# A change to a kernel

A Trainium2 kernel in raw Bass. Each change is traced through the code before it is run; then its result is given, and at the end why.

## The inputs

The reference program's inputs, by name, type and shape:

~~~text
x: float32 [16, 64, 512]
ctx_4096: float32 [16, 64, 512]
pos_BxS2: int32 [16, 64]
mask_BxSxS2_ik0: int32 [16, 64, 64]
L0_xattn_Wq: float32 [64, 64]
L0_xattn_bq: float32 [64]
L0_xattn_Wk: float32 [64, 64]
L0_xattn_bk: float32 [64]
L0_xattn_Wv: float32 [64, 64]
L0_xattn_bv: float32 [64]
L0_xattn_Wo: float32 [64, 64]
L0_xattn_bo: float32 [64]
L0_ffn_gate_w: float32 [512, 8]
L0_ffn_expert_w: float32 [8, 512, 512]
L1_ffn_gate_w: float32 [512, 8]
L1_ffn_up_w: float32 [512, 1024]
L1_ffn_down_w: float32 [1024, 512]
L1_ffn_fc1_w: float32 [512, 256]
L1_ffn_fc2_w: float32 [256, 512]
L1_ffn_expert_w: float32 [256, 256]
L1_ffn_ln_gamma: float32 [512]
L1_ffn_ln_beta: float32 [512]
L2_xattn_Wq: float32 [512, 4096]
L2_xattn_Wk: float32 [512, 1024]
L2_xattn_Wv: float32 [512, 1024]
L2_xattn_Wo: float32 [4096, 512]
L2_ffn_weight: float32 [512, 512]
L2_ffn_bias: float32 [512]
L2_ffn_centroids: float32 [64, 512]
L2_ffn_assignments: int32 [512]
L3_xattn_Wq: float32 [512, 512]
L3_xattn_bq: float32 [512]
L3_xattn_Wk: float32 [512, 512]
L3_xattn_bk: float32 [512]
L3_xattn_Wv: float32 [512, 512]
L3_xattn_bv: float32 [512]
L3_xattn_interference: float32 [16, 4, 4]
L3_xattn_amp: float32 [1]
L3_xattn_Wo: float32 [512, 512]
L3_xattn_bo: float32 [512]
L3_ffn_c1_w: float32 [16, 512]
L3_ffn_c2_w: float32 [1792, 16]
L3_ffn_w1: float32 [1792, 512]
L3_ffn_w2t: float32 [1792, 512]
~~~

## The kernel

This version passes the check below. Parts that the changes do not touch are left out, as marked.

~~~python
from contextlib import ExitStack
import numpy as np
import concourse.bass as bass
from concourse import mybir
F32 = mybir.dt.float32
F32R = mybir.dt.float32r
I32 = mybir.dt.int32
U32 = mybir.dt.uint32
ALU = mybir.AluOpType
ACT = mybir.ActivationFunctionType
AX = mybir.AxisListType.X
P = 128
B, S, D = 16, 64, 512
NT = B * S // P
DC = D // P
# ... lines 16 to 126 left out
class Machine:
    def __init__(self, nc, ctx, dram, out):
# ... lines 129 to 132 left out
        self.bank = ctx.enter_context(nc.psum_tensor("banks", [P, 8, 512], F32))
# ... lines 134 to 137 left out
        self.turned, self.xt_done = self.sem("turned"), self.sem("xt_done")
# ... lines 139 to 151 left out
    def use(self, name, words, split=0):
# ... lines 153 to 206 left out
def stay_busy(m, pe, b, n):
    for _ in range(n):
        mm(pe, m.bank[:, b, 0:256], m.const("ident"), m.A[:, CONST:CONST + 256])
# ... lines 210 to 215 left out
def attn0(m):
    f, A, bank, dram = m.f, m.A, m.bank, m.dram
# ... lines 218 to 265 left out
    def tensor(pe):
# ... lines 267 to 300 left out
        stay_busy(m, pe, 4, 10)
# ... lines 302 to 486 left out
def ffn0(m):
    f, r, A, bank, dram = m.f, m.r, m.A, m.bank, m.dram
# ... lines 489 to 505 left out
    x_done = m.sem("ffn0_x")
# ... lines 507 to 545 left out
    def vector(v):
        v.wait_ge(*start)
        m.scale(v, 1, XN)
        for t in range(NT):
            v.wait_ge(*m.xt_done(t + 1))
# ... lines 551 to 576 left out
        v.wait_ge(*wrep_done(1))
        for e in range(E0):
            for t in range(NT):
                v.wait_ge(*expert_mm(e * NT + t + 1))
                x = f(X + t * D, D)
                v.scalar_tensor_tensor(x, bank[:, t, :], f(WREP + e * NT + t, 1), x, ALU.mult, ALU.add).then_inc(x_done.sem, 1)
                if e == E0 - 1:
                    v.wait_ge(*x_done(e * NT + t + 1))
                    m.moments(v, 2, t)
    def scalar(act):
        act.wait_ge(*start)
        for t in range(NT):
            act.wait_ge(*m.turned(t + 1))
            act.activation(xs[0][:, :, t * P:(t + 1) * P], bank[:, t % 4, :].rearrange("p (c n) -> p c n", c=DC),
                           ACT.Copy).then_inc(m.xt_done.sem, 1)
        act.wait_ge(*gate_in(16))
        act.activation(r(GS, 32), f(GATE, 32), ACT.Copy).then_inc(ghi.sem, 1)
        def high(e):
            act.wait_ge(*expert_in[e % 3](16 * (e // 3 + 1)))
            if e >= 2:
                act.wait_ge(*expert_mm((e - 1) * NT))
            if e == 1:
                act.wait_ge(*gate_mm(2))
            act.activation(r(EXS + e % 2 * 2 * LOT, LOT), f(STAGED + e % 3 * LOT, LOT), ACT.Copy).then_inc(ehi.sem, 1)
        high(0)
        gate_rows(m, act, gate_mm, 0, rows_done, XN)
        act.wait_ge(*gap_done(1))
        act.activation(f(TMP, NT), f(TMP, NT), ACT.Exp).then_inc(frac_done.sem, 1)
        for e in range(1, E0):
            high(e)
    def pool(g):
        g.wait_ge(*start)
        for e in range(E0):
            g.wait_ge(*ehi(e + 1))
            g.tensor_tensor(r(EXS + e % 2 * 2 * LOT + LOT, LOT), f(STAGED + e % 3 * LOT, LOT),
                            r(EXS + e % 2 * 2 * LOT, LOT).bitcast(F32), ALU.subtract).then_inc(elo.sem, 1)
        m.rsqrt(g, 2)
    m.end = x_done(E0 * NT)
    m.measured = 2
    return tensor, vector, scalar, pool, sync
UP, DOWN, UPH, DOWNH = R + 12288, R + 16384, R + 20480, R + 24576
LAT, PROD1, MH, ML = R + 9216, R + 32768, R + 28672, R + 30720
NL, NU1 = LAT1 // P, INT1 // P
GATEH, GATEL, LOG1, TOP1, RW1, NMAX1, KSUM1 = (W0 + x for x in (0, 32, 64, 128, 192, 200, 208))
def attn1(m):
    f, A, bank, dram = m.f, m.A, m.bank, m.dram
    XN, KE, KV, KET = R, R + 4096, R + 8192, R + 24576
    NMAX, KSUM = NMAX1, KSUM1
    EXT, FC2, FC1T, GATE, MIXF = LAT, LAT + 512, LAT + 1536, LAT + 2560, LAT
    m.use("linear", 33856)
    ups = [m.buf(f"up1_{n}", at, DC * INT1, F32R) for n, at in (("hi", UPH), ("lo", UP))]
    downs = [m.buf(f"down1_{n}", at, NU1 * D, F32R) for n, at in (("hi", DOWNH), ("lo", DOWN))]
    mixs = [m.buf(f"latent1_{n}", at, DC * D, F32R) for n, at in (("hi", MH), ("lo", ML))]
    gates = [m.buf(f"gate1_{n}", at, DC * E0, F32R) for n, at in (("hi", GATEH), ("lo", GATEL))]
    f1_in, lat_in = m.sem("ffn1_in", 16), m.sem("latent1_in", 16)
    prod_mm, prod_out, mix_mm, mix_out, mix_hi, mix_lo = (
        m.sem(f"latent1_{n}", k) for n, k in (("prod_mm", NL), ("prod", NL), ("mix_mm", DC), ("mix", DC), ("mix_hi", DC),
                                              ("mix_lo", DC)))
    gate_hi, gate_lo, up_hi, up_lo, down_hi, down_lo = (
        m.sem(f"ffn1_{n}", k) for n, k in (("gate_hi", 1), ("gate_lo", 1), ("up_hi", 4), ("up_lo", 4), ("down_hi", 4),
                                           ("down_lo", 4)))
    m.w1 = ups, downs, mixs, gates
    m.w1_ready = mix_lo, gate_lo, up_lo, down_lo
    nmax_done, ke_done, ket_mm, ket_out, kv_mm, kv_done = (
        m.sem(f"attn1_{n}", NT) for n in ("nmax", "ke", "ket_mm", "ket", "kv_mm", "kv"))
    nbias_done, xe_done, sums_mm, rsum_done = (
        m.sem(f"attn1_{n}", k) for n, k in (("nbias", 1), ("xe", NT), ("sums_mm", 1), ("rsum", 1)))
    wide_mm, q_done, o_mm, x_done = (m.sem(f"attn1_{n}", NT) for n in ("wide_mm", "q", "o_mm", "x"))
    start = m.end
    def sync(sp):
        sp.wait_ge(*start)
# ... lines 648 to 653 stand in the diff
            for k in range(NL):
                s = mm(pe, bank[:, 6 + j, :], f(EXT + k * LAT1 + j * P, P), f(FC2 + k * D, D), k, NL)
            s.then_inc(prod_mm.sem, 1)
        for t in range(NT):
            pe.wait_ge(*ke_done(t + 1))
            if t >= 2:
                pe.wait_ge(*ket_out(t - 1))
            turn4(m, pe, t % 2, f(KE + t * D, D)).then_inc(ket_mm.sem, 1)
        pe.wait_ge(*m.ct_in(16))
        pe.wait_ge(*ket_out(NT))
        for t in range(NT):
            if t >= 2:
                pe.wait_ge(*kv_done(t - 1))
            for c in range(DC):
                s = mm(pe, bank[:, 2 + t % 2, 0:P], f(KET + c * N + t * P, P), f(CT + c * N + t * P, P), c, DC)
            s.then_inc(kv_mm.sem, 1)
        for t in range(NT):
            at = CONST + CONST_AT["selw"][0] + P - 16 - 16 * (t % 2)
            pe.wait_ge(*xe_done(t + 1))
            s = mm(pe, bank[t // 2 * 32:t // 2 * 32 + 32, 4, :], A[:, at:at + 32], f(XN + t * D, D), t % 2, 2)
        s.then_inc(sums_mm.sem, 1)
        pe.wait_ge(*rsum_done(1))
        def widen(t):
            at = CONST + CONST_AT["selt"][0] + t * P
            if t >= 2:
                pe.wait_ge(*q_done(t - 1))
            mm(pe, bank[:, t % 2, :], A[:, at:at + P], f(KE, D)).then_inc(wide_mm.sem, 1)
        def mix(c, k):
            if k == 0 and c >= 2:
                pe.wait_ge(*mix_out(c - 1))
            s = mm(pe, bank[:, 5 - c % 2, :], f(FC1T + k * D + c * P, P), f(PROD1 + k * D, D), k, NL)
            if k == NL - 1:
                s.then_inc(mix_mm.sem, 1)
        widen(0)
        pe.wait_ge(*kv_done(NT))
        pe.wait_ge(*prod_out(NL))
        for t in range(NT):
            if t + 1 < NT:
                widen(t + 1)
            pe.wait_ge(*q_done(t + 1))
            if t >= 2:
                pe.wait_ge(*x_done(t - 1))
            mm(pe, bank[:, 6 + t % 2, :], f(KV + t * P, P), f(XN + t * D, D)).then_inc(o_mm.sem, 1)
            mix(t // NL, t % NL)
    def vector(v):
        v.wait_ge(*start)
        for t in range(NT):
            v.tensor_reduce(f(NMAX + t, 1), f(C + t * D, D), axis=AX, op=ALU.max, negate=True).then_inc(nmax_done.sem, 1)
        v.wait_ge(*ke_done(NT))
        m.own(v, v.reciprocal(f(KSUM, NT), f(KSUM, NT)))
        v.wait_ge(*m.rstd_done(2 * 2 + 2))
        m.own(v, v.tensor_tensor(f(NBIAS, NT), f(MEAN, 2 * NT, NT, 2)[:, :, 0], f(RSTD, NT), ALU.mult))
        v.tensor_scalar(f(NBIAS, NT), f(NBIAS, NT), -1.0, None, ALU.mult).then_inc(nbias_done.sem, 1)
        for t in range(NT):
            v.wait_ge(*kv_mm(t + 1))
            v.scalar_tensor_tensor(f(KV + t * P, P), bank[:, 2 + t % 2, 0:P], f(KSUM + t, 1), m.const("block8"),
                                   ALU.mult, ALU.mult).then_inc(kv_done.sem, 1)
        v.wait_ge(*sums_mm(1))
        v.reciprocal(f(KE, D), bank[:, 4, :]).then_inc(rsum_done.sem, 1)
        def query(t):
            v.wait_ge(*wide_mm(t + 1))
            xq = f(XN + t * D, D)
            v.tensor_tensor(xq, xq, bank[:, t % 2, :], ALU.mult).then_inc(q_done.sem, 1)
        query(0)
        for t in range(NT):
            if t + 1 < NT:
                query(t + 1)
            v.wait_ge(*o_mm(t + 1))
            x = f(X + t * D, D)
            v.tensor_tensor(x, bank[:, 6 + t % 2, :], x, ALU.add).then_inc(x_done.sem, 1)
            v.wait_ge(*x_done(t + 1))
# ... lines 725 to 776 left out
def ffn1(m):
    f, bank, dram = m.f, m.bank, m.dram
# ... lines 779 to 857 left out
    def vector(v):
# ... lines 859 to 866 left out
        def x_low(t):
            v.wait_ge(*m.xt_done(8 + t + 1))
# ... lines 869 to 928 left out
    def scalar(act):
        act.wait_ge(*start)
        for t in range(NT):
            act.wait_ge(*m.turned(8 + t + 1))
            act.activation(xs[0][:, :, t * P:(t + 1) * P], bank[:, t % 4, :].rearrange("p (c n) -> p c n", c=DC),
                           ACT.Copy).then_inc(m.xt_done.sem, 1)
# ... lines 935 to 1006 left out
def attn2(m):
    f, r, bank, dram, nc = m.f, m.r, m.bank, m.dram, m.nc
# ... lines 1009 to 1071 left out
    def tensor(pe):
        pe.wait_ge(*m.rows_read)
        stay_busy(m, pe, 7, 16)
# ... lines 1075 to 1093 left out
        def k_rows(g, h):
            to = take(("k", g, h, 0))
            for c in range(DC):
                s = mm(pe, to, f(STG_KV + g % 2 * 1024 + c * D2, D2), f(CT + c * N + h * HALF, HALF), c, DC)
            s.then_inc(use_mm.sem, 1)
# ... lines 1099 to 1165 left out
        k_rows(0, 0)
        k_rows(0, 1)
# ... lines 1168 to 1173 left out
        for g in range(G2):
# ... lines 1175 to 1186 left out
            if nxt:
                pe.wait_ge(*kv_in(16 * (g + 2)))
                k_rows(g + 1, 0)
# ... lines 1190 to 1211 left out
            if nxt:
                k_rows(g + 1, 1)
# ... lines 1214 to 1218 left out
    def vector(v):
        v.wait_ge(*start)
        m.scale(v, 4, C)
        for t in range(NT):
            v.wait_ge(*m.xt_done(16 + t + 1))
# ... lines 1224 to 1329 left out
    def scalar(act):
        act.wait_ge(*start)
        for t in range(NT):
            act.wait_ge(*m.turned(16 + t + 1))
            act.activation(xs[0][:, :, t * P:(t + 1) * P], bank[:, t % 4, :].rearrange("p (c n) -> p c n", c=DC),
                           ACT.Copy).then_inc(m.xt_done.sem, 1)
# ... lines 1336 to 1408 left out
            rot = f(ROT + i % 2 * HALF, HALF)
            g_.wait_ge(*rot_copied(i + 1))
            g_.tensor_tensor(rot, rot, f(SIN + h * HALF, HALF), ALU.mult).then_inc(rot_sin.sem, 1)
        def divide(g, h):
            rows, tot = f(SC + h * 1024, 1024, 16, 64), f(SOFT + 32 * h + 16, 16)
            g_.wait_ge(*sum_done(2 * g + h + 1))
            g_.tensor_tensor(rows, rows, tot.unsqueeze(2).broadcast_to([P, 16, 64]), ALU.mult).then_inc(att_done.sem, 1)
        g_.wait_ge(*start)
        for u in uses[0:6]:
            rotary(u)
        for g in range(G2):
            nxt = g + 1 < G2
            rotary(("q", g, 0, 1))
            rotary(("q", g, 1, 1))
            divide(g, 0)
            rotary(("q", g, 2, 1))
            rotary(("q", g, 3, 1))
            if nxt:
                g_.wait_ge(*wq_hi(g + 2))
                for lo in (0, LQ // 2):
                    cut = slice(lo, lo + LQ // 2)
                    g_.tensor_tensor(wqs[1][:, cut], f(STG_Q, LQ)[:, cut], wqs[0][:, cut].bitcast(F32),
                                     ALU.subtract).then_inc(wq_lo.sem, 1)
                rotary(("k", g + 1, 0, 0))
                rotary(("q", g + 1, 0, 0))
            divide(g, 1)
            if nxt:
                rotary(("q", g + 1, 1, 0))
                rotary(("q", g + 1, 2, 0))
                rotary(("k", g + 1, 1, 0))
                rotary(("q", g + 1, 3, 0))
    m.end = bank_v(len(by_vector))
    return tensor, vector, scalar, pool, sync
W3, WO3, SM3 = R, R + 31744, R + 8192
C1S, C1H = W0, W0 + 384
MIX, SI, BVB = R + 11296, R + 8736, R + 6144
def ffn2(m):
    f, bank, dram = m.f, m.bank, m.dram
    WT, CENT, XN = R + 12288, C + 2048, R + 19456
    DT, ASG, AHOT, RSEL, ONES, YD, QSEL = (R + 14336 + 512 * j for j in range(7))
    YS = (YD, QSEL + 256)
    m.use("dense", 33856)
    w_in, cent_in, asg_in = m.sem("ffn2_w_in"), m.sem("ffn2_cent_in"), m.sem("ffn2_assign_in")
    m.w3_in, m.wo3_in, m.sm3_in = m.sem("attn3_w_in"), m.sem("attn3_wo_in"), m.sem("attn3_small_in")
    ahot_done, dots_mm, sub_done, exp_done = (
        m.sem(f"ffn2_{n}") for n in ("ahot", "dots_mm", "sub", "exp"))
    hit_done, count_mm, csel_done, rsel_mm, rsel_done = (
        m.sem(f"ffn2_{n}") for n in ("hit", "count_mm", "csel", "rsel_mm", "rsel"))
    dense_mm, y_done, sel_done, x_done = (m.sem(f"ffn2_{n}") for n in ("dense_mm", "y", "sel", "x"))
    start = m.end
    m.mix_done = m.sem("attn3_mix")
    def sync(sp):
        sp.wait_ge(*start)
        m.load(sp, WT, dram["ffn2"][:, 0:DC * D], w_in)
        m.load(sp, CENT, dram["ffn2"][:, DC * D:], cent_in)
        sp.dma_start(f(ASG, D).bitcast(I32), dram["assign"]).then_inc(asg_in.sem, 16)
        m.load(sp, SM3, dram["small3"], m.sm3_in)
        m.load(sp, W3, dram["attn3"], m.w3_in)
        m.load(sp, WO3, dram["wo3"], m.wo3_in)
    def tensor(pe):
        stay_busy(m, pe, 6, 15)
        pe.wait_ge(*start)
        for t in range(NT):
            pe.wait_ge(*m.xn_done(32 + t + 1))
            if t >= 4:
                pe.wait_ge(*m.xt_done(24 + t - 3))
            turn4(m, pe, t % 4, f(XN + t * D, D)).then_inc(m.turned.sem, 1)
        pe.wait_ge(*m.xt_done(24 + NT))
        pe.wait_ge(*cent_in(16))
        pe.wait_ge(*w_in(16))
        for t in range(NT):
# ... lines 1480 to 1485 stand in the diff
        s.then_inc(count_mm.sem, 1)
        pe.wait_ge(*csel_done(1))
        pe.wait_ge(*ahot_done(1))
        mm(pe, bank[:, 5, :], f(QSEL + 32, P)[0:NCL, :], f(AHOT, D)[0:NCL, :]).then_inc(rsel_mm.sem, 1)
        for t in range(NT):
            if t >= 4:
                pe.wait_ge(*y_done(t - 3))
            for c in range(DC):
                s = mm(pe, bank[:, t % 4, :], f(XT + c * N + t * P, P), f(WT + c * D, D), c, DC)
            s.then_inc(dense_mm.sem, 1)
    def vector(v):
        v.wait_ge(*start)
        for t in range(NT):
            m.moments(v, 5, t)
        m.scale(v, 5, XN)
        v.wait_ge(*asg_in(16))
        v.memset(f(ONES, P), 1.0)
        m.own(v, v.tensor_copy(f(ASG, D), f(ASG, D).bitcast(I32)))
        m.own(v, v.tensor_scalar(f(AHOT, D), f(ASG, D), 0.0, float(NCL), ALU.is_lt, ALU.mult))
        m.own(v, v.tensor_tensor(f(ASG, D), f(ASG, D), f(AHOT, D), ALU.add))
        m.own(v, v.tensor_scalar(f(ASG, D), f(ASG, D), 0.0, float(NCL - 1), ALU.max, ALU.min))
        v.tensor_scalar(f(AHOT, D), f(ASG, D), m.const("posid")[:, 0:1], None, ALU.is_equal).then_inc(ahot_done.sem, 1)
        v.wait_ge(*m.sm3_in(16))
        m.own(v, v.tensor_scalar(f(SI, 16), f(SM3 + 12, 16), 0.1, f(SM3 + 28, 1), ALU.mult, ALU.mult))
        for T in range(DC):
            mix = f(MIX + T * P, P)
            m.own(v, v.tensor_tensor(mix.rearrange("p (a b) -> p a b", b=M3),
                                     m.const("block4").rearrange("p (a b) -> p a b", b=M3),
                                     f(SI + 4 * T, M3).unsqueeze(1).broadcast_to([P, P // M3, M3]), ALU.mult))
            v.tensor_tensor(mix, mix, m.const("ident"), ALU.add)
            s = v.tensor_scalar(f(BVB + T * P, P), f(ONES, P), f(SM3 + 8 + T, 1), None, ALU.mult)
        s.then_inc(m.mix_done.sem, 1)
        dt, top8 = f(DT, 512, NT, NCL), f(QSEL, NT)
        wide8 = top8.unsqueeze(2).broadcast_to([P, NT, NCL])
        b7 = bank[:, 7, :].rearrange("p (t n) -> p t n", t=NT)
        v.wait_ge(*dots_mm(1))
        m.own(v, v.tensor_reduce(top8, b7, axis=AX, op=ALU.max))
        v.tensor_tensor(dt, b7, wide8, ALU.subtract).then_inc(sub_done.sem, 1)
        v.wait_ge(*exp_done(1))
        m.own(v, v.tensor_reduce(top8, dt, axis=AX, op=ALU.add))
        m.own(v, v.reciprocal(top8, top8))
        m.own(v, v.tensor_tensor(dt, dt, wide8, ALU.mult))
        v.tensor_scalar(dt, dt, 0.01, None, ALU.is_gt).then_inc(hit_done.sem, 1)
        v.wait_ge(*hit_done(1))
        m.own(v, v.tensor_reduce(top8, dt, axis=AX, op=ALU.max))
        v.wait_ge(*count_mm(1))
        m.own(v, v.tensor_scalar(f(QSEL + 16, 1)[0:NCL, :], bank[0:NCL, 6, 0:1], 0.0, None, ALU.is_gt))
        v.tensor_scalar(f(QSEL + 32, P)[0:NCL, :], f(ONES, P)[0:NCL, :], f(QSEL + 16, 1)[0:NCL, :], None,
                        ALU.mult).then_inc(csel_done.sem, 1)
        for t in range(NT):
            y, x = f(YS[t % 2], D), f(X + t * D, D)
            v.wait_ge(*dense_mm(t + 1))
            v.tensor_tensor(y, bank[:, t % 4, :], f(CENT + DC * NCL, D), ALU.add).then_inc(y_done.sem, 1)
            v.wait_ge(*sel_done(t + 1))
            v.scalar_tensor_tensor(x, y, f(QSEL + t, 1), x, ALU.mult, ALU.add).then_inc(x_done.sem, 1)
            v.wait_ge(*x_done(t + 1))
            m.moments(v, 6, t)
    def scalar(act):
        act.wait_ge(*start)
        for t in range(NT):
            act.wait_ge(*m.turned(24 + t + 1))
            act.activation(f(XT, DC * N, DC, N)[:, :, t * P:(t + 1) * P], bank[:, t % 4, :].rearrange(
                "p (c n) -> p c n", c=DC), ACT.Copy).then_inc(m.xt_done.sem, 1)
        act.wait_ge(*sub_done(1))
        act.activation(f(DT, 512), f(DT, 512), ACT.Exp, scale=10.0).then_inc(exp_done.sem, 1)
        act.wait_ge(*rsel_mm(1))
        act.activation(f(RSEL, D), bank[:, 5, :], ACT.Copy).then_inc(rsel_done.sem, 1)
    def pool(g):
        m.rsqrt(g, 5)
        g.wait_ge(*rsel_done(1))
        for t in range(NT):
# ... lines 1557 to 1563 left out
def attn3(m):
    f, A, bank, dram = m.f, m.A, m.bank, m.dram
# ... lines 1566 to 1569 left out
    ONE, INV, KRAW = W0 + 768, R + 10880, R + 11296
    UN = 4
    NU = DC * UN
    PR = [R + 2048, R + 6144, R + 4096] + [(XT, R + 6144, XT + 2048)[j % 3] for j in range(3, NU)]
    scale3 = 8 ** -0.5
    m.w1_in, m.w1_last, vd_in = m.sem("ffn3_w1_in"), m.sem("ffn3_w1_last"), m.sem("attn3_vd_in")
    fold_mm, fold_out, bias_mm, bias_out, mask_bias = (
        m.sem(f"attn3_{n}") for n in ("fold_mm", "fold_out", "bias_mm", "bias_out", "mask_bias"))
    vn_mm, vn_out, q_mm, q_out, k_mm, k_out, bo_done = (
        m.sem(f"attn3_{n}") for n in ("vn_mm", "vn_out", "q_mm", "q_out", "k_mm", "k_out", "bo"))
    zero_set, vx_done, score_mm, score_read, exp_done = (
        m.sem(f"attn3_{n}") for n in ("zero", "vx", "score_mm", "score_read", "exp"))
    one_set, inv_done, turn_mm, turn_out, o_mm, ot_done = (
        m.sem(f"attn3_{n}") for n in ("one", "inv", "turn_mm", "turn_out", "o_mm", "ot"))
    m.c1_in, k_raw = m.sem("ffn3_c1_in"), m.sem("attn3_k_raw")
    start = m.end
    vx = f(VX, 16 * 2 * P).rearrange("p (b a h m d) -> p b a h m d", b=16, a=2, h=4, m=M3)
    def by_state(at):
        return f(at, P).rearrange("p (h d m) -> p h m d", h=4, d=8)
    def sync(sp):
        m.load(sp, C1S, dram["c1"], m.c1_in)
        sp.wait_ge(*fold_mm(12))
        sp.wait_ge(*vn_out(NT))
        for T in range(DC):
            if T:
                sp.wait_ge(*vx_done(2 * T))
            for rep in range(2):
                for b2 in range(2):
                    dst = f(VD, 16 * P, NT, 2, P)[rep * S:(rep + 1) * S, :, b2, :]
                    src = A[b2 * S:(b2 + 1) * S, VN:VN + NT * D].rearrange("p (t f) -> p t f", t=NT)
                    sp.dma_start(dst, src[:, :, T * P:(T + 1) * P]).then_inc(vd_in.sem, 16)
        sp.wait_ge(*vx_done(2 * DC))
        m.load(sp, W1, dram["w1"][:, 0:3 * INTER], m.w1_in)
        sp.wait_ge(*turn_mm(4 * 13 + 4))
        m.load(sp, W1 + 3 * INTER, dram["w1"][:, 3 * INTER:], m.w1_last)
    def tensor(pe):
        pe.wait_ge(*m.y_read)
        pe.wait_ge(*m.mix_done(1))
        pe.wait_ge(*m.w3_in(16))
        for i, w in enumerate("vkq"):
            for c in range(DC):
                n = i * DC + c
                if n >= 4:
                    pe.wait_ge(*fold_out(n - 3))
                for T in range(DC):
                    to, mix = bank[:, n % 4, T * P:(T + 1) * P], f(MIX + T * P, P)
                    if w == "v":
                        to, mix = to.rearrange("p (h m d) -> p h m d", h=4, m=M3), by_state(MIX + T * P)
                    s = mm(pe, to, f(W3 + "qkv".index(w) * 2048 + T * D + c * P, P), mix)
                s.then_inc(fold_mm.sem, 1)
        for j in range(8):
            mm(pe, bank[:, 6, j:j + 1], f(MIX + j % DC * P, P), f(SM3 + j, 1))
        for T in range(DC):
            s = mm(pe, bank[:, 7, T * P:(T + 1) * P].rearrange("p (h m d) -> p h m d", h=4, m=M3),
                   f(BVB + T * P, P), by_state(MIX + T * P))
        s.then_inc(bias_mm.sem, 1)
        pe.wait_ge(*fold_out(12))
        for t in range(NT):
            if t >= 6:
                pe.wait_ge(*bias_out(2))
            for c in range(DC):
                s = mm(pe, bank[:, t, :], f(CT + c * N + t * P, P), f(FW["v"] + c * D, D), c, DC)
            s.then_inc(vn_mm.sem, 1)
        def k_rows(T, h, b, chunks):
            for c in chunks:
                s = mm(pe, bank[:, b, :], f(FW["k"] + c * D + T * P, P), f(CT + c * N + h * HALF, HALF), c, DC)
            if chunks[-1] == DC - 1:
                s.then_inc(k_mm.sem, 1)
        def q_rows(i):
            T, h = i // 2, i % 2
            if i >= 4:
                pe.wait_ge(*q_out(i - 3))
# ... lines 1642 to 1647 stand in the diff
                pe.wait_ge(*vn_out(b + 1))
            else:
# ... lines 1650 to 1658 stand in the diff
            pe.wait_ge(*q_out(2 * T + u // 2 + 1))
            if j:
                pe.wait_ge(*score_read(j))
            else:
                pe.wait_ge(*k_out(2))
            for p in range(2):
                for b2 in range(2):
                    b = 4 * u + 2 * p + b2
                    for h in range(4):
                        rows = slice(32 * h, 32 * h + 32)
                        s = mm(pe, bank[b2 * S:(b2 + 1) * S, h, p * 256:(p + 1) * 256], f(QT + T * N + b * S, S)[rows, :],
                               f(KX + b * 256, 256)[rows, :])
            s.then_inc(score_mm.sem, 1)
        def turn(j, h):
            pe.wait_ge(*exp_done(j + 1))
            if 4 * j + h >= 2:
                pe.wait_ge(*turn_out(4 * j + h - 1))
            else:
                pe.wait_ge(*q_out(5 + h))
            for x in range(4):
                s = pe.transpose(bank[:, 4 + h % 2, x * P:(x + 1) * P], f(PR[j] + (h * 4 + x) * P, P),
                                 m.const("ident"))
            s.then_inc(turn_mm.sem, 1)
        def times_v(j):
            T, u = j // UN, j % UN
            pe.wait_ge(*turn_out(4 * j + 4))
            pe.wait_ge(*vx_done(2 * T + u // 2 + 1))
            pe.wait_ge(*zero_set(3))
            pe.wait_ge(*one_set(1))
            if j:
                pe.wait_ge(*ot_done(j))
            else:
                pe.wait_ge(*q_out(7))
            for p in range(2):
                for b2 in range(2):
                    b = 4 * u + 2 * p + b2
                    for a in range(2):
                        for h in range(4):
                            mm(pe, bank[32 * h:32 * h + 32, 6, (2 * p + b2) * S:(2 * p + b2 + 1) * S],
                               f(VX + (b * 2 + a) * P + 32 * h, 32), f(PT + (h * 4 + p * 2 + a) * P + b2 * S, S), a, 2)
            for p in range(2):
                for a in range(2):
                    for h in range(4):
# ... lines 1702 to 1710 stand in the diff
            q_rows(i)
        score(1)
        for i in range(4, 6):
            q_rows(i)
        for j in range(NU):
            if j + 2 < NU:
                score(j + 2)
            if j == 0:
                q_rows(6)
                q_rows(7)
            for h in range(4):
                turn(j, h)
            n = (j + 5) // 2
            if n < 2 * DC:
                if j == 0:
                    pe.wait_ge(*q_out(8))
                    k_rows(1, 0, 7, range(DC))
                elif j % 2:
                    pe.wait_ge(*k_raw(n - 2))
                    k_rows(n // 2, n % 2, 7, range(2))
                else:
                    k_rows(n // 2, n % 2, 7, range(2, DC))
            times_v(j)
    def vector(v):
        v.wait_ge(*start)
        m.scale(v, 6, XN)
        v.wait_ge(*bias_out(2))
        v.tensor_tensor(f(BKM, 16, DC, M3), f(BQK + 4, DC).unsqueeze(2).broadcast_to([P, DC, M3]),
                        m.const("is_m").unsqueeze(1).broadcast_to([P, DC, M3]), ALU.mult).then_inc(mask_bias.sem, 1)
        for t in range(NT):
            v.wait_ge(*vn_mm(t + 1))
            v.tensor_tensor(f(VN + t * D, D), bank[:, t, :], f(BVS, D), ALU.add).then_inc(vn_out.sem, 1)
        def top(j):
            scores = bank[:, 0:4, :].rearrange("p h (g k) -> p (h g) k", k=S)
            pr, top = f(PR[j], 2048, 32, S), f(SOFT, 32)
            v.wait_ge(*score_mm(j + 1))
            m.own(v, v.tensor_reduce(top, scores, axis=AX, op=ALU.max))
            if j >= 3:
                v.wait_ge(*turn_mm(4 * (j - 2)))
            if j == 3:
                v.wait_ge(*q_mm(8))
            v.tensor_tensor(pr, scores, top.unsqueeze(2).broadcast_to([P, 32, S]), ALU.subtract).then_inc(score_read.sem, 1)
        def divide(j):
            T, u = j // UN, j % UN
            v.wait_ge(*o_mm(j + 1))
            v.reciprocal(f(INV, 256), bank[:, 6, 256:512]).then_inc(inv_done.sem, 1)
            v.wait_ge(*inv_done(j + 1))
            v.tensor_tensor(f(OT + T * N + u * 256, 256), bank[:, 6, 0:256], f(INV, 256), ALU.mult).then_inc(ot_done.sem, 1)
        top(0)
        top(1)
        for j in range(NU):
            if j:
                divide(j - 1)
            if j + 2 < NU:
                top(j + 2)
        divide(NU - 1)
    def scalar(act):
        act.wait_ge(*start)
        for n in range(12):
            act.wait_ge(*fold_mm(n + 1))
            act.activation(f(FW["vkq"[n // DC]] + n % DC * D, D), bank[:, n % 4, :], ACT.Copy).then_inc(fold_out.sem, 1)
        act.wait_ge(*bias_mm(1))
        act.activation(f(BQK, 8), bank[:, 6, 0:8], ACT.Copy).then_inc(bias_out.sem, 1)
        act.activation(f(BVS, D), bank[:, 7, :], ACT.Copy).then_inc(bias_out.sem, 1)
        def queries(i):
            T, h = i // 2, i % 2
            act.wait_ge(*q_mm(i + 1))
            act.activation(f(QT + T * N + h * HALF, HALF), bank[:, 4 + i % 4, :], ACT.Identity,
                           bias=f(BQK + T, 1)).then_inc(q_out.sem, 1)
        def first_keys(h):
            act.wait_ge(*k_mm(h + 1))
            for k in range(M3):
                s = act.activation(f(KX + h * 2048, 2048, 8, M3, S)[:, :, k, :], bank[:, h, :].rearrange(
                    "p (b s) -> p b s", s=S), ACT.Identity, scale=m.const("is_m")[:, k:k + 1], bias=f(BKM + k, 1))
            s.then_inc(k_out.sem, 1)
        def raw_keys(n):
            act.wait_ge(*k_mm(n + 1))
            if n > 2:
                act.wait_ge(*k_out(n))
            act.activation(f(KRAW, HALF), bank[:, 7, :], ACT.Copy).then_inc(k_raw.sem, 1)
        def exps(j):
            pr = f(PR[j], 2048)
            act.wait_ge(*score_read(j + 1))
            act.activation(pr, pr, ACT.Exp, scale=scale3).then_inc(exp_done.sem, 1)
        def turned(j):
            for h in range(4):
                act.wait_ge(*turn_mm(4 * j + h + 1))
                if j:
# ... lines 1799 to 1810 stand in the diff
        act.wait_ge(*zero_set(1))
        for k in range(M3):
            s = act.activation(f(ONE + k // 2 * 32 + k * 8, 8), m.const("m_half")[:, 2 * (k % 2):2 * (k % 2) + 1].broadcast_to(
                [P, 8]), ACT.Copy)
        s.then_inc(one_set.sem, 1)
# ... lines 1816 to 1825 stand in the diff
    def pool(g):
        g.memset(f(ONE, 64), 0.0).then_inc(zero_set.sem, 1)
        for t in range(NT):
            x = f(X + t * D, D)
            g.wait_ge(*m.xn_done(40 + t + 1))
            g.tensor_tensor(x, x, f(SM3 + 29, D), ALU.add).then_inc(bo_done.sem, 1)
        g.wait_ge(*q_mm(8))
        for a in range(2):
            g.memset(vx[:, :, a, :, 2 - 2 * a:4 - 2 * a, :].rearrange("p b h m d -> p b h (m d)"), 0.0).then_inc(zero_set.sem, 1)
        def values(T, h):
            g.wait_ge(*vd_in(64 * (T + 1)))
            if T:
                g.wait_ge(*o_mm(UN * (T - 1) + 2 * h + 2))
            for k in range(M3):
                s = g.tensor_scalar(vx[:, 8 * h:8 * h + 8, k // 2, :, k, :].rearrange("p b h d -> p b h d"),
                                    f(VD + h * 1024, 1024).rearrange("p (b h m d) -> p b h m d", b=8, h=4, m=M3)[:, :, :, k, :],
                                    m.const("m_half")[:, 2 * (k % 2):2 * (k % 2) + 1], None, ALU.mult)
            s.then_inc(vx_done.sem, 1)
        def keys(T, h):
            g.wait_ge(*k_raw(2 * T + h - 1))
            g.wait_ge(*score_mm(UN * (T - 1) + 2 * h + 2))
            for k in range(M3):
                s = g.tensor_scalar(f(KX + h * 2048, 2048, 8, M3, S)[:, :, k, :], f(KRAW, HALF, 8, S),
                                    m.const("is_m")[:, k:k + 1], f(BKM + T * M3 + k, 1), ALU.mult, ALU.add)
            s.then_inc(k_out.sem, 1)
        for n in range(2 * DC):
            if n > 1:
                keys(n // 2, n % 2)
            values(n // 2, n % 2)
    m.ot_done, m.o_mm, m.bo_done = ot_done, o_mm, bo_done
    return tensor, vector, scalar, pool, sync
def ffn3(m):
    f, bank, dram = m.f, m.bank, m.dram
    OT, W1, W2 = R + 20480, R, R + 24576
    XN, C2, HS, EQ = C, C + 2048, R + 21504, R + 31744
    K1, K2 = DC * INTER, NI * D
    xs = [shaped(m.buf(f"x3_{n}", at, DC * N, F32R)[:, :], (DC, N)) for n, at in (("hi", XT), ("lo", CT))]
    w1s = [m.buf(f"w1_{n}", at, K1, F32R) for n, at in (("hi", R + 7168), ("lo", W1))]
    w2s = [m.buf(f"w2_{n}", at, K2, F32R) for n, at in (("hi", R + 14336), ("lo", W2))]
    c1s = [m.buf(f"c1_{n}", at, DC * 96, F32R) for n, at in (("hi", C1H), ("lo", C1S))]
    c2s, c2h = m.buf("c2_stacked", C2, INTER, F32R), m.buf("c2_high", XN, INTER, F32R)
    low, lowh = m.buf("low_stacked", XN, N, F32R), m.buf("low_high", XN + 1024, N, F32R)
    hts = [m.buf(f"ht_{n}", at, 2 * D, F32R) for n, at in (("hi", HS + 1024), ("lo", HS + 2048))]
    c2_in, w2_in, stored = m.sem("ffn3_c2_in"), m.sem("ffn3_w2_in"), m.sem("stored")
    w1_hi, w1_lo, w2_hi, w2_lo = (m.sem(f"ffn3_{n}") for n in ("w1_hi", "w1_lo", "w2_hi", "w2_lo"))
    c1_hi, c1_lo, c2_hi, c2_lo = (m.sem(f"ffn3_{n}") for n in ("c1_hi", "c1_lo", "c2_hi", "c2_lo"))
    wo_mm, wo_add, xlo = m.sem("attn3_wo_mm"), m.sem("attn3_x"), m.sem("ffn3_xlo")
    low_mm, low_hi, low_lo = (m.sem(f"ffn3_{n}") for n in ("low_mm", "low_hi", "low_lo"))
    inter_mm, inter_read, eq_done, h_mm, h_read = (
        m.sem(f"ffn3_{n}") for n in ("inter_mm", "inter_read", "eq", "h_mm", "h_read"))
    hturned, ht_hi, ht_lo, out_mm, x_done = (m.sem(f"ffn3_{n}") for n in ("hturned", "ht_hi", "ht_lo", "out_mm", "x"))
    units = [(t, j, min(D, INTER - j * D)) for t in range(NT) for j in range(4)]
    NU = len(units)
    def sync(sp):
        sp.wait_ge(*m.o_mm(16))
        m.load(sp, W2, dram["w2"], w2_in)
        m.load(sp, C2, dram["c2"], c2_in, part=96)
        for t in range(NT):
            sp.wait_ge(*x_done(t + 1))
            sp.dma_start(m.out[t * P:(t + 1) * P, :], f(X + t * D, D)).then_inc(stored.sem, 16)
        sp.wait_ge(*stored(16 * NT))
    def tensor(pe):
        pe.wait_ge(*m.wo3_in(16))
        def project(t):
            pe.wait_ge(*m.ot_done(12 + t // 2 + 1))
            if t >= 4:
                pe.wait_ge(*wo_add(t - 3))
            for c in range(DC):
                s = mm(pe, bank[:, t % 4, :], f(OT + c * N + t * P, P), f(WO3 + c * D, D), c, DC)
            s.then_inc(wo_mm.sem, 1)
        def turn_x(t):
            pe.wait_ge(*m.xn_done(48 + t + 1))
            if t >= 4:
                pe.wait_ge(*xlo(t - 3))
            turn4(m, pe, 4 + t % 4, f(XN + t % 4 * D, D)).then_inc(m.turned.sem, 1)
        def hidden(u):
            t, j, wd = units[u]
            if u >= 2:
                pe.wait_ge(*h_read(u - 1))
            for c in range(DC):
                s = mm3(pe, bank[:, 2 + u % 2, 0:wd], [x[:, c, t * P:(t + 1) * P] for x in xs],
                        [w[:, c * INTER + j * D:c * INTER + j * D + wd] for w in w1s], c, DC)
            s.then_inc(h_mm.sem, 1)
        def inter(u):
            t, j, wd = units[u]
            if u >= 2:
                pe.wait_ge(*inter_read(u - 1))
            mm(pe, bank[:, u % 2, 0:wd], low[0:96, t * P:(t + 1) * P], c2s[0:96, j * D:j * D + wd]).then_inc(inter_mm.sem, 1)
        def turn_h(w):
            wd = units[w][2]
            pe.wait_ge(*h_read(w + 1))
            if w >= 2:
                pe.wait_ge(*ht_lo(w - 1))
            for k in range(wd // P):
                s = pe.transpose(bank[:, 4 + w % 2, k * P:(k + 1) * P], f(HS + w % 2 * D + k * P, P), m.const("ident"))
            s.then_inc(hturned.sem, 1)
        def out(w):
            t, j, wd = units[w]
            pe.wait_ge(*ht_lo(w + 1))
            if j == 0 and t >= 2:
                pe.wait_ge(*x_done(t - 1))
            if t == 0:
                pe.wait_ge(*w2_lo(min(NI, 4 * j + 4)))
            for k in range(wd // P):
                s = mm3(pe, bank[:, 6 + t % 2, :], [h[:, w % 2 * D + k * P:w % 2 * D + (k + 1) * P] for h in hts],
                        [x[:, (j * 4 + k) * D:(j * 4 + k + 1) * D] for x in w2s], j * 4 + k, NI)
            s.then_inc(out_mm.sem, 1)
        for t in range(NT - 1):
            project(t)
        turn_x(0)
        turn_x(1)
        project(NT - 1)
        for t in range(2, 4):
            turn_x(t)
        pe.wait_ge(*xlo(1))
# ... lines 1941 to 1946 stand in the diff
        pe.wait_ge(*wo_add(NT))
        pe.wait_ge(*c1_lo(1))
        for h in range(2):
            for c in range(DC):
                s = mm3(pe, bank[0:96, h, :], [x[:, c * 96:(c + 1) * 96] for x in c1s],
                        [x[:, c, h * HALF:(h + 1) * HALF] for x in xs], c, DC)
            s.then_inc(low_mm.sem, 1)
        hidden(1)
        pe.wait_ge(*c2_lo(1))
# ... lines 1956 to 1961 stand in the diff
                inter(u)
                hidden(u)
            out(u - 2)
    def vector(v):
        v.wait_ge(*c1_hi(1))
        v.tensor_tensor(c1s[1][:, :], f(C1S, DC * 96), c1s[0][:, :].bitcast(F32), ALU.subtract).then_inc(c1_lo.sem, 1)
        def add_wo(t):
            x = f(X + t * D, D)
            v.wait_ge(*wo_mm(t + 1))
            v.wait_ge(*m.bo_done(t + 1))
            v.tensor_tensor(x, bank[:, t % 4, :], x, ALU.add).then_inc(wo_add.sem, 1)
            v.wait_ge(*wo_add(t + 1))
            m.moments(v, 7, t)
        def scale(t):
            if t % 4 == 0:
                v.wait_ge(*m.rstd_done(2 * 7 + t // 4 + 1))
            if t >= 4:
                v.wait_ge(*m.turned(40 + t - 3))
            v.tensor_scalar(f(XN + t % 4 * D, D), f(X + t * D, D), f(MEAN + 2 * t, 1), f(RSTD + t, 1), ALU.subtract,
                            ALU.mult).then_inc(m.xn_done.sem, 1)
        def x_low(t):
            v.wait_ge(*m.xt_done(40 + t + 1))
            v.tensor_tensor(xs[1][:, :, t * P:(t + 1) * P], bank[:, 4 + t % 4, :].rearrange("p (c n) -> p c n", c=DC),
                            xs[0][:, :, t * P:(t + 1) * P].bitcast(F32), ALU.subtract).then_inc(xlo.sem, 1)
        for t in range(6):
            add_wo(t)
        for t in range(4):
            scale(t)
        add_wo(6)
        x_low(0)
        x_low(1)
        add_wo(7)
        x_low(2)
        x_low(3)
        for t in range(4, NT):
            scale(t)
        for t in range(4, NT):
            x_low(t)
        v.wait_ge(*c2_hi(1))
        v.tensor_tensor(c2s[32:64, :], f(C2, INTER)[32:64, :], c2h[32:64, :].bitcast(F32),
                        ALU.subtract).then_inc(c2_lo.sem, 1)
        for h in range(2):
            v.wait_ge(*low_hi(h + 1))
            if h == 0:
                v.wait_ge(*c2_lo(1))
            v.tensor_tensor(low[64:96, h * HALF:(h + 1) * HALF], bank[64:96, h, :],
                            lowh[64:96, h * HALF:(h + 1) * HALF].bitcast(F32), ALU.subtract).then_inc(low_lo.sem, 1)
        def pick(u):
            wd = units[u][2]
            nb = wd // BLK
            blocks = f(EQ + u % 3 * D, wd).rearrange("p (n k) -> p n k", k=BLK)
            tops = f(SOFT + u % 2 * 16, nb)
            rows = bank[:, u % 2, 0:wd].rearrange("p (n k) -> p n k", k=BLK)
            v.wait_ge(*inter_mm(u + 1))
            m.own(v, v.tensor_reduce(tops, rows, axis=AX, op=ALU.max))
            v.tensor_tensor(blocks, rows, tops.unsqueeze(2).broadcast_to([P, nb, BLK]), ALU.is_equal).then_inc(inter_read.sem, 1)
        def mask(w):
            wd = units[w][2]
            nb = wd // BLK
            eq = f(EQ + w % 3 * D, wd)
            blocks = eq.rearrange("p (n k) -> p n k", k=BLK)
            tops = f(SOFT + 32 + w % 2 * 16, nb)
            v.wait_ge(*eq_done(w + 1))
            m.own(v, v.tensor_reduce(tops, blocks, axis=AX, op=ALU.max))
            m.own(v, v.tensor_tensor(blocks, blocks, tops.unsqueeze(2).broadcast_to([P, nb, BLK]), ALU.is_equal))
            v.wait_ge(*h_mm(w + 1))
            if w >= 2:
                v.wait_ge(*hturned(w - 1))
            v.scalar_tensor_tensor(f(HS + w % 2 * D, wd), bank[:, 2 + w % 2, 0:wd], 0.0, eq,
                                   ALU.max, ALU.mult).then_inc(h_read.sem, 1)
        def h_low(w):
# ... lines 2033 to 2053 left out
    def scalar(act):
# ... lines 2055 to 2070 left out
        def x_high(t):
            act.wait_ge(*m.turned(40 + t + 1))
            act.activation(xs[0][:, :, t * P:(t + 1) * P], bank[:, 4 + t % 4, :].rearrange("p (c n) -> p c n", c=DC),
                           ACT.Copy).then_inc(m.xt_done.sem, 1)
# ... lines 2075 to 2148 left out
~~~

## The check

Each version is built for the chip and then run in the instruction-level simulator with its race detector on. The run must end, and the outputs must be finite and agree with the reference within bounds. A version can fail by a data race, a semaphore race, a deadlock, NaN or inf, wrong values, a read of memory that it has not written, or a refusal by the build. The simulator fills memory that was never written with NaN and refuses most reads of bytes that still belong to an earlier tile.

## Change 1, to the kernel above

~~~diff
--- before.py
+++ after.py
@@ -648,6 +648,7 @@
         m.load(sp, LAT, dram["latent1"], lat_in)
         m.load(sp, UP, dram["ffn1"], f1_in)
     def tensor(pe):
+        stay_busy(m, pe, 5, 13)
         pe.wait_ge(*start)
         pe.wait_ge(*lat_in(16))
         for j in range(NL):
@@ -1480,6 +1481,7 @@
             for c in range(DC):
                 s = mm(pe, bank[:, 7, t * NCL:(t + 1) * NCL], f(XT + c * N + t * P, P), f(CENT + c * NCL, NCL), c, DC)
         s.then_inc(dots_mm.sem, 1)
+        stay_busy(m, pe, 4, 10)
         pe.wait_ge(*hit_done(1))
         for t in range(NT):
             s = mm(pe, bank[0:NCL, 6, 0:1], f(DT + t * NCL, NCL), f(ONES, 1), t, NT)
@@ -1642,6 +1644,9 @@
             for c in range(DC):
                 s = mm(pe, bank[:, 4 + i % 4, :], f(FW["q"] + c * D + T * P, P), f(XT + c * N + h * HALF, HALF), c, DC)
             s.then_inc(q_mm.sem, 1)
+        for h in range(2):
+            pe.wait_ge(*vn_out(h + 1))
+            k_rows(0, h, h, range(DC))
         for t in range(NT):
             b = 2 + t % 6
             if t < 6:
@@ -1650,9 +1655,7 @@
                 pe.wait_ge(*m.xt_done(32 + t - 5))
             pe.wait_ge(*m.xn_done(40 + t + 1))
             turn4(m, pe, b, f(XN + t * D, D)).then_inc(m.turned.sem, 1)
-            if t % 4 == 3:
-                pe.wait_ge(*vn_out(t // 4 + 1))
-                k_rows(0, t // 4, t // 4, range(DC))
+        pe.wait_ge(*m.xt_done(32 + NT))
         def score(j):
             T, u = j // UN, j % UN
             pe.wait_ge(*k_out(2 * T + u // 2 + 1))
@@ -1702,9 +1705,7 @@
                         s = mm(pe, bank[32 * h:32 * h + 32, 6, 256 + p * P:256 + (p + 1) * P], f(ONE + 32 * a, 32),
                                f(PT + (h * 4 + p * 2 + a) * P, P), a, 2)
             s.then_inc(o_mm.sem, 1)
-        pe.wait_ge(*m.xt_done(32 + 4))
         q_rows(0)
-        pe.wait_ge(*m.xt_done(32 + NT))
         q_rows(1)
         score(0)
         for i in range(2, 4):
@@ -1799,12 +1800,12 @@
                     act.wait_ge(*o_mm(j))
                 act.activation(f(PT + h * 512, 512), bank[:, 4 + h % 2, :], ACT.Copy).then_inc(turn_out.sem, 1)
         act.wait_ge(*mask_bias(1))
+        first_keys(0)
+        first_keys(1)
         for t in range(NT):
             act.wait_ge(*m.turned(32 + t + 1))
             act.activation(f(XT, DC * N, DC, N)[:, :, t * P:(t + 1) * P], bank[:, 2 + t % 6, :].rearrange(
                 "p (c n) -> p c n", c=DC), ACT.Copy).then_inc(m.xt_done.sem, 1)
-        first_keys(0)
-        first_keys(1)
         for i in range(6):
             queries(i)
         exps(0)
@@ -1816,10 +1817,9 @@
         for j in range(NU):
             if j == 0:
                 queries(6)
+                queries(7)
             if j + 1 < NU:
                 exps(j + 1)
-            if j == 0:
-                queries(7)
             turned(j)
             if j % 2 == 0 and j // 2 + 2 < 2 * DC:
                 raw_keys(j // 2 + 2)
@@ -1941,6 +1941,7 @@
         pe.wait_ge(*w1_lo(DC))
         pe.wait_ge(*wo_add(NT - 1))
         hidden(0)
+        stay_busy(m, pe, 0, 9)
         for t in range(4, NT):
             turn_x(t)
         pe.wait_ge(*xlo(NT))
@@ -1956,6 +1957,7 @@
         pe.wait_ge(*low_lo(2))
         inter(0)
         inter(1)
+        stay_busy(m, pe, 6, 11)
         for u in range(2, NU + 2):
             turn_h(u - 2)
             if u < NU:
~~~

### Trace

1. Hunks in order:
 - attn1 `tensor`: 13 dummy matmuls into bank 5, before `pe.wait_ge(*start)`.
 - ffn2 `tensor`: 10 into bank 4, after `dots_mm`.
 - attn3 `tensor`: both `k_rows(0, h, h)` go ahead of the turns (banks 0, 1; `vn_out`, `k_mm`); `xt_done(32 + NT)` is waited once after the turns and two later waits go.
 - attn3 `scalar`: `first_keys` goes ahead of the XT copies; `queries(7)` ahead of `exps(1)`.
 - ffn3 `tensor`: 9 into bank 0 after `hidden(0)`, 11 into bank 6 after `inter(1)`.

2. Operands of `stay_busy`: `mm(pe, bank[:, b, 0:256], ident, A[:, CONST:CONST + 256])`. Output is 256 fp32 columns, 1 KiB of one bank, and the sources are constants already used by earlier calls. They are legal. Each call is therefore a question of who last read the bank.

3. attn1, bank 5. PE reaches the call straight after ffn0's tensor code, before `start`, which is ffn0's `x_done(E0 * NT)`. Who reads bank 5 in ffn0? Vector runs `v.wait_ge(*expert_mm(e * NT + t + 1))`, then `scalar_tensor_tensor(x, bank[:, t, :], ...)` with `x_done` +1.
 - e=0, t=0: wait 1, bank 0, x_done 1.
 - e=1, t=5: wait 14, bank 5, x_done 14.
 - e=E0-1, t=5: wait 8(E0-1)+6, reads all 512 columns of bank 5, x_done 8(E0-1)+6.

 That last read begins only after PE has finished the matmuls for that tile. PE then has tiles 6 and 7 of the same expert to do. To reuse banks 6 and 7 it needs only the previous expert's reads, x_done 8(E0-2)+7 and 8(E0-2)+8 = 8(E0-1). Neither reaches 8(E0-1)+6.

4. Can something else order it? The wait that does is `pe.wait_ge(*start)`, at 8·E0, and it now stands below the dummy matmuls. Queue order on PE orders PE's own writes, not Vector's read; the Trainium skill's PSUM page says that a TensorE write and a VectorE read on the same bank and quadrant at once is a collision that hardware neither arbitrates nor stalls. ffn0's tensor body is in the omitted lines 507 to 545, so an extra wait at its tail cannot be excluded, but no printed line has one. Beyond the overlap, the dummy product could replace columns 0 to 255 of the last expert's tile 5 before they are added to X. This one stays open as a race.

5. ffn2, bank 4. Turns and dense use `t % 4`, banks 0 to 3; others use 5, 6, 7. PE has passed `start` and `xt_done(24 + NT)`, so earlier Vector and ScalarE reads on those in-order queues are behind it. attn3's bank 4 writes are later on PE. No conflict.

6. attn3 PE. `k_rows(0, 0)` into bank 0 follows `vn_out(1)`, `k_rows(0, 1)` into bank 1 follows `vn_out(2)`; FW is covered by `fold_out(12)`. Turns use banks 2 to 7: t=0 bank 2 after `vn_out(3)`, t=5 bank 7 after `vn_out(8)`, t=6 bank 2 after xt_done 33, t=7 bank 3 after 34. `q_rows(0)` into bank 4 then follows xt_done 40, later than its removed wait of 36. `score(0)` over banks 0 to 3 waits `k_out(2)` and the same 40.

7. attn3 ScalarE: could the early `first_keys` deadlock? It needs k_mm 1 and 2. PE gives these after vn_out, which in attn3 needs from ScalarE only fold_out and bias_out; both precede it on ScalarE. BKM is covered by `mask_bias(1)`. KX's address is in the omitted lines 1566 to 1569, so whether it overlaps XN cannot be told.

8. `queries(7)` needs q_mm 8. PE reaches `q_rows(7)` past `score(2)` (score_read 2, from `top(1)`) and q_out 4; none needs `exps(1)`. `turn(0, 0)` comes after both on PE. No cycle.

9. ffn3, bank 0: readers were `add_wo(0)` and `add_wo(4)`; PE waited `wo_add(NT - 1)` = 7, which covers 5. Bank 6: turns t=2 and 6 are read by ScalarE then `x_low`, and `xlo(NT)` is waited. `out(0)` opens its own group afterwards. Both hold.

10. Weighing: the sole fault is PE's write of bank 5 above `pe.wait_ge(*start)`, unordered with Vector's last-expert read of bank 5. It comes early and a race detector should report it whatever the timing. Wrong values would be second. The forecast is a data race, the reservation being the unseen tail of ffn0's tensor code.

Verdict before the run: it fails with a data race (chance of passing: 11 in 100).

### Result

The version failed with a data race.

~~~text
PsumBankConflict: PSUM bank conflict (core 0): PE WRITE(banks) and the earlier DVE READ(banks) both use PSUM bank 5, partitions 0-31, and nothing orders them: the earlier instruction is DVE instruction #317 and engine PE is only synchronized with DVE instructions through #300.
Prior Instruction I-3016 : DVE TensorScalarPtr wait:S[ffn0_expert_mm]>=62 out=[dt.float32@arena_49_set+2560:[[19120, 128], [1, 512]]] in=[dt.float32@banks_set+2560:[[4096, 128], [1, 512]], dt.float32@experts_1886_set+4157:[[12288, 128], [1, 1]], dt.float32@arena_49_set+2560:[[19120, 128], [1, 512]]] op0=AluOpType.mult reverse0=False op1=AluOpType.add reverse1=False apply_transpose=False is_tensor_scalar_addr=False is_scalar_tensor_tensor=True is_tensor_tensor_scan=False negate_second_output=False  update:S[ffn0_x]++1
Current Instruction I-3129 :  PE Matmult out=[dt.float32@banks_set+2560:[[4096, 128], [1, 256]]] in=[dt.float32@arena_49_set+16384:[[19120, 128], [1, 256]], dt.float32@arena_49_set+16384:[[19120, 128], [1, 128]]] start_tensor_calc=True stop_tensor_calc=True tile_size=(128, 128) tile_position=(0, 0) 
~~~

## Trying a fix

Steps 3, 4 and 10 found it. The prior `ffn0_expert_mm` wait of 62 is e=7, t=5, DVE #317; the current PE Matmult is the dummy, synchronized through #300. A wait for `ffn0_x` at 62, E0 * NT - 2, orders the read and keeps the dummies before `start`.

~~~diff
--- before.py
+++ after.py
@@ -612,4 +612,5 @@
                             r(EXS + e % 2 * 2 * LOT, LOT).bitcast(F32), ALU.subtract).then_inc(elo.sem, 1)
         m.rsqrt(g, 2)
+    m.bank5_read = x_done(E0 * NT - 2)
     m.end = x_done(E0 * NT)
     m.measured = 2
@@ -643,4 +644,5 @@
         m.sem(f"attn1_{n}", k) for n, k in (("nbias", 1), ("xe", NT), ("sums_mm", 1), ("rsum", 1)))
     wide_mm, q_done, o_mm, x_done = (m.sem(f"attn1_{n}", NT) for n in ("wide_mm", "q", "o_mm", "x"))
+    bank5_read = m.bank5_read
     start = m.end
     def sync(sp):
@@ -649,4 +651,5 @@
         m.load(sp, UP, dram["ffn1"], f1_in)
     def tensor(pe):
+        pe.wait_ge(*bank5_read)
         stay_busy(m, pe, 5, 13)
         pe.wait_ge(*start)
~~~

Vector raises `ffn0_x` in tile order, so 62 means that the last read of bank 5 is complete. Increments 63 and 64 come later on Vector, and neither needs attn1's PE work, so no deadlock or semaphore race follows. The other dummy calls have their readers behind waits. The main reservation is attn3: the address of KX is left out, and the earlier `first_keys` could overwrite data still being read. Chance of passing: 85 in 100.

The patched version passed the check.

The run confirms that the patched version, not run on a chip, passes with the other hunks kept. The wait at `E0 * NT - 2` cures the fault with no order beyond the needed read. It gives up dummy matmuls before that read ends, but still lets them overlap Vector's tiles 6 and 7. Moving the call below `pe.wait_ge(*start)` would also order it, at the cost of that overlap. No hunk was tested alone.

## Why change 1 failed

The deciding rule, from the Trainium skill's PSUM page, is that a TensorE write and a VectorE read in one bank and quadrant must be ordered. Before the change, `pe.wait_ge(*start)` stood ahead of attn1's first matmul and covered all of Vector's bank reads in ffn0. On a chip. The overlap could raise a collision, give wrong data, or lose the tile before it is added to X. Not run on a chip.

The trace in hindsight. Steps 3 and 4 decided it: the last read of bank 5 has a count of its own, and the only printed wait that covers it stood below the new matmuls. Step 3's claim that reusing banks 6 and 7 needs only the previous expert's reads (55 and 56) rested on ffn0's left-out tensor body. The message does not give those two counts, but it shows that no wait on PE reached the read, which is all that step 3 needed, and it settles step 4's doubt about an extra wait at the tail. Step 7 left open whether KX overlaps XN. The patched version keeps that hunk, and the check found no fault there. Step 10's second outcome, wrong values, would come from the same write, which the patched version orders after the read.

To carry over. When filler matmuls are placed ahead of a phase's start wait, find the last read or write of their PSUM bank, in the quadrants they write, by each other engine in the earlier phases. Check that the waits already passed on PE order each of these before the filler, directly or through another engine's waits.
